# A change to a kernel

A Trainium2 kernel in raw Bass. Each change is traced through the code before it is run; then its result is given, and at the end why.

## The inputs

From the reference program:

~~~python
kernel_name = 'mk_gnn_ffn_d1_gnn_r8_351ed9'
~~~

The reference program's inputs, by name, type and shape:

~~~text
x: float32 [6250, 256]
src: int32 [206250]
dst: int32 [206250]
L0_gnn_W: float32 [4, 256, 64]
L0_gnn_a_src: float32 [4, 64]
L0_gnn_a_dst: float32 [4, 64]
L0_ffn_gate_w: float32 [256, 16]
L0_ffn_gate_b: float32 [16]
L0_ffn_w1: float32 [16, 256, 512]
L0_ffn_b1: float32 [16, 512]
L0_ffn_w2: float32 [16, 512, 256]
L0_ffn_b2: float32 [16, 256]
L0_ffn_gamma: float32 [256]
L0_ffn_beta: float32 [256]
~~~

## The kernel

This version passes the check below. Parts that the changes do not touch are left out, as marked.

~~~python
import math
from contextlib import ExitStack
import concourse.bass as bass
from concourse import mybir
F32 = mybir.dt.float32
I32 = mybir.dt.int32
BF16 = mybir.dt.bfloat16
ALU = mybir.AluOpType
ACT = mybir.ActivationFunctionType
AX = mybir.AxisListType
P = 128
G = 4
# ... lines 13 to 24 left out
RMAX = bass.bass_isa.ReduceOp.max
# ... lines 26 to 29 left out
SOON = AHEAD + 1
SLACK = 4
HAND_ROWS = (4, 3)
# ... lines 33 to 38 stand in the diff
    counted = rounds is None
    if counted:
        rounds = (count - head - tail) // unroll
    def peeled(i):
        for stage, lag in stages:
            if 0 <= i - lag and (not counted or i - lag < count):
                stage(i - lag, (i - lag) % unroll, (i - lag) // unroll)
    for i in range(head):
        peeled(i)
    if callable(rounds):
        rounds = rounds()
    with eng.Fori(0, rounds) as r:
        for u in range(unroll):
            for stage, lag in stages:
                at = head + u - lag
                stage(r * unroll + at, at % unroll, r + at // unroll)
    if counted:
        for i in range(head + rounds * unroll, count + last):
            peeled(i)
        return
    for i in range(last):
        for stage, lag in stages:
            if i < lag:
                at = head + i - lag
                stage(rounds * unroll + at, at % unroll, rounds + at // unroll)
# ... lines 64 to 72 left out
def early(item, depth):
    return isinstance(item, int) and item < depth
def gnn_moe_kernel(nc, E, x, x_turned, src_cols, dst_cols, dst_flat, dst_last, W, a_src, a_dst, gate_w, gate_b, w1, b1, w2, b2, gamma, beta, out):
    N, D = out.shape
    HEADS, DH = a_src.shape
    EXPERTS, _, F = w1.shape
    TOP = 2
    NT = -(-N // P)
    REST = N - (NT - 1) * P
    KD = D // P
    FC = F // P
    ROW = D + HEADS
# ... lines 85 to 89 left out
    FULL = E // (G * P)
    VISITS = FULL + NT
# ... lines 92 to 95 left out
    DR, NA = 4, AHEAD_TILES
    HEAD = (NA * P * TOP - EXPERTS * (P - 1)) // P // DR * DR
    MOST = (N * TOP + EXPERTS * (P - 1)) // P
    TILES = HEAD + -(-(MOST - HEAD) // DR) * DR
# ... lines 100 to 106 left out
    norm_rows = nc.dram_tensor("norm_rows", [NT * P, D], F32).ap()
    pair_rows = nc.dram_tensor("pair_rows", [(TOP * NT + TILES) * P, D], F32).ap()
    whole = ExitStack()
    def sem(name):
        return nc.alloc_semaphore(name=name)
    def sb(ctx, name, shape, dt=F32):
        return ctx.enter_context(nc.sbuf_tensor(name, shape, dt))
    def ps(ctx, name, shape=(P, 512)):
        return ctx.enter_context(nc.psum_tensor(name, list(shape), F32))
    def over(ap, shape):
        return ap.to_broadcast(shape)
    with whole:
# ... lines 119 to 123 left out
        slot_ends = sb(whole, "slot_ends", [P, TILES, 2], I32)
        tile_word = sb(whole, "tile_word", [1, TILES], I32)
        run_table = sb(whole, "run_table", [1, 2, 2 * EXPERTS], I32)
# ... lines 127 to 164 left out
        def bulk_rstd(step, stats, at, ready, kept=None):
# ... lines 166 to 173 left out
        def stepper(eng, semaphore, base=0):
            count = [0]
            def step(instruction):
                count[0] += 1
                instruction.then_inc(semaphore, 1)
                eng.wait_ge(semaphore, base + count[0])
            return step
        apart = sem("apart")
# ... lines 182 to 201 left out
        with ExitStack() as ctx:
# ... lines 203 to 230 left out
            block = ctx.enter_context(nc.Block())
# ... lines 232 to 234 left out
            def _(sp):
                sp.dma_start(wcat[:, :, 0:D], W).then_inc(a_w, 16)
                def load_rows(part):
# ... lines 238 to 240 left out
                    else:
                        for i, landed in enumerate(a_piece):
                            piece = slice(i * PIECE, (i + 1) * PIECE)
                            sp.dma_start(xs[:, piece, :], x[:, piece, :]).then_inc(landed, 16)
# ... lines 245 to 258 left out
                for t in range(NT):
                    sp.wait_ge(a_z, t + 1)
                    sp.dma_start(z_table[t * P:(t + 1) * P, :], z_out[:, t % ZR, 0:ROW]).then_inc(a_store[t % ZR], 16)
# ... lines 262 to 280 left out
            def _(act):
# ... lines 282 to 297 left out
                def copy_z(t, s, r):
# ... lines 299 to 305 left out
                    nc.scalar.activation(z_out[:, s % ZR, :], psZ[s % 4][:, 0:D + 2 * HEADS], ACT.Copy,
                                         scale=rstd[:, bass.ds(t, 1)]).then_inc(a_z, 1)
                pipeline(act, NT, PART, PART, [(next_root, 0), (copy_z, 0), (zero_sums, 0)], tail=PART + 1)
            @block.gpsimd
            def _(pool):
# ... lines 311 to 328 left out
                def arrive(part):
                    pool.wait_ge(a_x[part], 16)
                    pool.sem_inc(a_arrived, 1)
                def arrive_turned(pieces):
                    for i in pieces:
                        pool.wait_ge(a_xT[i], 16)
                        pool.sem_inc(a_turned, 1)
                for landed in a_piece[1:]:
                    pool.wait_ge(landed, 16)
# ... lines 338 to 353 left out
            def _(dve):
# ... lines 355 to 372 left out
                def tile_stats(t, s, r):
                    nc.vector.bn_stats(stats[:, bass.ds(t, 1), :].rearrange("p o s -> p (o s)"),
                                       xs[:, bass.ds(t, 1), :].rearrange("p o c -> p (o c)")).then_inc(a_stats, 1)
# ... lines 376 to 417 left out
                def aside(t, s, r):
# ... lines 419 to 427 left out
                    if t == TABLES + 3:
# ... lines 429 to 434 left out
                        nc.vector.tensor_scalar(below[:, 0, 0:VISITS], iota_w[:, 0:VISITS], thr[:, 2:3], None, ALU.is_ge).then_inc(a_ge, 1)
# ... lines 436 to 480 left out
            def _(pe):
# ... lines 482 to 486 left out
                def aside(t, s, r):
                    if not isinstance(t, int):
                        return
                    if t == TABLES + 2:
                        pe.wait_ge(a_b1, 16)
                        nc.tensor.transpose(psW[:, 0:EXPERTS * FC], b1_sb[:, :], ident[0:EXPERTS * FC, 0:EXPERTS * FC]).then_inc(a_b1_ps, 1)
# ... lines 493 to 495 left out
                    if t == TABLES + 4:
                        pe.wait_ge(a_ge, 2)
                        nc.tensor.matmul(psA[1][:, 0:VISITS], ones[0:NT, :], below[0:NT, 0, 0:VISITS], start=True, stop=True).then_inc(a_cnt, 1)
                        nc.tensor.matmul(psA[2][:, 0:GROUPS], ones[0:NT, :], below[0:NT, 1, 0:GROUPS], start=True, stop=True).then_inc(a_cnt, 1)
                        nc.tensor.matmul(psA[0][:, 0:1], ones[0:NT, :], thr[0:NT, 4:5], start=True, stop=True).then_inc(a_cnt, 1)
                def project(t, s, r):
                    if early(t, 1):
                        pe.wait_ge(a_centred, KD)
# ... lines 504 to 518 left out
        b_over = sem("b_over"); b_go = sem("b_go")
# ... lines 520 to 526 left out
        b_astep = sem("b_astep"); b_asquare = sem("b_asquare"); b_ahot = sem("b_ahot")
        b_msg = sem("b_msg"); b_sum = sem("b_sum"); b_acc = sem("b_acc"); b_es = sem("b_es")
        b_fstep = sem("b_fstep"); b_reset = sem("b_reset"); b_rden = sem("b_rden"); b_scaled = sem("b_scaled"); b_added = sem("b_added")
        b_stats = sem("b_stats"); b_var = sem("b_var")
        b_root = sem("b_root"); b_ready = sem("b_ready"); b_xn = sem("b_xn"); b_xT_ps = sem("b_xT_ps"); b_xT = sem("b_xT")
        b_log_ps = sem("b_log_ps"); b_log = sem("b_log"); b_saved = [sem(f"b_saved{i}") for i in range(2)]
# ... lines 533 to 547 left out
        XN = 2
# ... lines 549 to 555 left out
        assert sorted(one.num for one in PER_PASS) == list(range(b_pstep.num, b_saved[-1].num + 1))
# ... lines 557 to 574 left out
        assert NA in [tiles.stop for tiles in CHOSEN]
# ... lines 576 to 581 left out
        A_LIST = A_PAST + 8 * PIECES + 7
        A_STEPS = A_LIST + TOP * NA + 2
# ... lines 584 to 591 left out
        with ExitStack() as ctx:
# ... lines 593 to 619 left out
            xn = sb(ctx, "xnb", [P, XN, D])
            xnT = sb(ctx, "xnTb", [P, XN, D])
            taken_a = sb(ctx, "taken_a", [P, EXPERTS, NA], BF16)
            cum_a = sb(ctx, "cum_a", [P, 1 + EXPERTS * NA], BF16)
            upto = sb(ctx, "upto", [P, 1 + EXPERTS])
            before_a, through_a = (cum_a[:, lo:lo + EXPERTS * NA].rearrange("p (e t) -> p e t", e=EXPERTS) for lo in range(2))
            small_i = sb(ctx, "small_i", [P, 2, EXPERTS], I32)
            own_a = sb(ctx, "own_a", [P, 2, EXPERTS, PIECE_TILES])
            slot_ai = sb(ctx, "slot_ai", [P, 2, TOP, NA], I32)
            low_a = sb(ctx, "low_a", [P, 3, P])
            high_a = sb(ctx, "high_a", [P, 3, CA + EXPERTS])
            parts_a = sb(ctx, "parts_a", [P, 2, TOP, NA])
            slot_a = parts_a[:, 0, :, :]
            HI, LO = range(2)
            def aside_of(s):
                return psM[s % 2][:, ROW:2 * D]
            END, HAS, TURN, COUNT, FIRST, LIMIT, LEFT, BASE, BEYOND, NTH = range(10)
# ... lines 637 to 645 stand in the diff
                        return sum(G - (h in BY_HAND) for h in range(s, upto, RING))
                    def relay(g, s, r):
                        sp.wait_ge(b_landed[s], 16 * (k * gathered(s, GROUPS) + gathered(s, g + 1)))
# ... lines 649 to 651 left out
                    def load_pair(g, at):
                        sp.dma_start(dst_bc[:, 2 * at:2 * at + 2, :].rearrange("p o f -> p (o f)"),
                                     over(dst_rows[bass.ds(g * (G * P), 2 * G * P)].unsqueeze(0), [P, 2 * G * P])).then_inc(b_dst[at], 16)
                    def replace_pair(g, at):
                        done = sp.value_load(group_free[:, g + 1 - ROWS + RING:g + 2 - ROWS + RING], min_val=1, max_val=VISITS)
# ... lines 657 to 661 left out
                    def fetch_row(m, p):
                        chunk = HAND_GROUPS[m] * G + G - 1
                        row = sp.value_load(src_idx[p:p + 1, chunk:chunk + 1]).with_bounds(min_val=0, max_val=NT * P - 1)
                        sp.dma_start(side[p:p + 1, m % 2, :], z_table[bass.ds(row, 1), :]).then_inc(b_side[m % 2], 16)
# ... lines 666 to 691 left out
                    for done, total in ((b_group, GROUPS), (b_rows, PAIRS), (b_S, VISITS), (b_ST, VISITS), (b_dest, VISITS), (b_estep, 4 * VISITS),
                                        (b_arg, VISITS), (b_p, VISITS), (b_msg, VISITS + 1), (b_sum, VISITS), (b_acc, VISITS), (b_es, VISITS),
                                        (b_astep, A_STEPS), (b_asquare, TOP * NA), (b_ahot, TOP * NA), (b_fstep, FIN_STEPS), (b_reset, NT), (b_rden, NB), (b_scaled, NT), (b_added, NT), (b_stats, NT), (b_var, len(SPANS)),
                                        (b_root, len(SPANS)), (b_ready, len(SPANS)), (b_xn, NT), (b_xT_ps, NT), (b_xT, NT), (b_log_ps, NT), (b_log, NT),
                                        *((b_saved[i], 16 * len(range(i, NT, XN))) for i in range(XN)), (b_pstep, PASS_STEPS), (b_nodes, 1)):
                        sp.wait_ge(done, total)
                    sp.wait_ge(b_over, 4 * k + 4)
                    sp.sem_inc(apart, 1)
                    sp.sem_clear(range(b_pstep.num, b_saved[-1].num + 1))
                    sp.sem_inc(b_go, 1)
            @block.gpsimd
# ... lines 703 to 708 stand in the diff
                        pool.sem_inc(apart, 1)
                        for c in range(G - 1 if g in BY_HAND else G):
                            at = src_idx[:, g * G + c:g * G + c + 1]
                            nc.gpsimd.indirect_dma_start(ring[:, s, c, :], None, z_table,
                                                         bass.IndirectOffsetOnAxis(ap=at, axis=0)).then_inc(b_landed[s], 16)
# ... lines 714 to 721 stand in the diff
                step(nc.vector.tensor_copy(nodes[:, :, 0:HEADS], esed[:, :, HEADS:SH]))
                step(nc.vector.tensor_copy(passes_left[:, 0:1], npass_i[:, :]))
# ... lines 724 to 729 stand in the diff
                        made[0] += 1
                        instruction.then_inc(b_pstep, 1)
                        dve.wait_ge(b_pstep, made[0])
                    den = acc[:, :, D:ROW]
# ... lines 734 to 750 left out
                    dve.sem_inc(apart, 1)
                    def make_ST(v, s, r):
# ... lines 753 to 760 left out
                        nc.vector.tensor_scalar(ST[:, s % MR, :], dst_bc[:, bass.ds(slot, 1), :].rearrange("p o f -> p (o f)"), iota_p[:, 0:1], None, ALU.is_equal).then_inc(b_ST, 1)
# ... lines 762 to 767 left out
                    def e_sum(v, s, r):
                        dve.wait_ge(b_dest, min(v + BANKED - s % BANKED, VISITS))
# ... lines 770 to 807 left out
                    def finish(i):
                        for n, tiles in enumerate(BATCHES):
                            at = slice(tiles.start, tiles.stop)
                            if i == CLOSES[n]:
                                dve.wait_ge(b_acc, DUE[tiles.stop - 1])
# ... lines 813 to 815 left out
                        if i + 1 in WEIGHED:
                            t, _ = WEIGHED[i + 1]
                            dve.wait_ge(b_scaled, t + 1)
# ... lines 819 to 821 left out
                        for p, batches in enumerate(SPANS):
# ... lines 823 to 827 left out
                            if i == ADDED[batches[-1]] + 2:
# ... lines 829 to 832 left out
                                dve.sem_inc(b_ready, 1)
                        if i - 2 in NORMED:
                            t, _ = NORMED[i - 2]
                            dve.wait_ge(b_log_ps, t + 1)
                            nc.vector.tensor_tensor(logits[:, t - CHOSEN_OF[t].start, :], psL, gate_row[:, :], ALU.add).then_inc(b_log, 1)
                        for lot in range(LOTS):
                            if i - 2 - lot in NORMED:
                                t, _ = NORMED[i - 2 - lot]
                                if t == CHOSEN_OF[t][-1]:
                                    dve.wait_ge(b_log, t + 1)
# ... lines 843 to 848 left out
                    def ahead(i):
# ... lines 850 to 852 left out
                        if i == AT:
# ... lines 854 to 858 left out
                            nc.vector.tensor_tensor(taken_a[:, :, :], *(hot[:, k, 0:NA, :].rearrange("p t e -> p e t") for k in range(TOP)), ALU.add).then_inc(b_astep, 1)
# ... lines 860 to 950 left out
                        if i == ON_TABLE:
                            in_turn()
                            nc.vector.tensor_scalar(slot_ends[:, 0:HEAD, 1], listed[:, 0:HEAD], -1.0, None, ALU.add).then_inc(b_astep, 1)
                            in_turn()
                            nc.vector.tensor_scalar(slot_ends[:, 0:HEAD, 0], slot_ends[:, 0:HEAD, 1], TOP.bit_length() - 1, None, ALU.arith_shift_right).then_inc(b_astep, 1)
                            assert early_steps[0] == A_STEPS
                    def take_aside(i, beside):
# ... lines 958 to 968 left out
                        if i == ON_RUN:
# ... lines 970 to 977 left out
                            nc.vector.tensor_copy(run_table[:, :, 0:EXPERTS],
                                                  beside[0:1, 2 * HEAD:2 * HEAD + 2 * EXPERTS].rearrange("p (a n) -> p a n", a=2)).then_inc(b_astep, 1)
# ... lines 980 to 995 left out
                    def accumulate(v, s, r):
                        if isinstance(v, int) and v + MSG_TO_ACC >= VISITS:
                            tile = dve.value_load(visit_tile[0:1, v:v + 1], min_val=0, max_val=NT - 1)
                        else:
                            tile = ((word[0] >> (RING.bit_length() - 1)) & (TILE_SPAN - 1)).with_bounds(min_val=0, max_val=NT - 1)
                        dve.wait_ge(b_sum, v + 1)
                        if not early(v, 1):
                            dve.wait_ge(b_acc, v)
                        dve.wait_ge(b_reset, min(v, NT - 1) + 1)
                        if v + SUMMED in WEIGHED:
                            dve.wait_ge(b_scaled, WEIGHED[v + SUMMED][0] + 1)
                        take_aside(v + SUMMED - 1, aside_of(s))
                        at = acc[:, bass.ds(tile, 1), :].rearrange("p o c -> p (o c)")
                        nc.vector.tensor_tensor(at, at, psM[s % 2][:, 0:ROW], ALU.add).then_inc(b_acc, 1)
                    written_out(VISITS, SR, [(e_sum, AHEAD), (look_up, AHEAD + 1), (e_add, AHEAD), (make_ST, 0), (e_lrelu, AHEAD),
                                                       (accumulate, AHEAD + 1 + MSG_TO_ACC), (e_shift, AHEAD), (one_hot, AHEAD + 1),
                                                       (e_clamp, AHEAD), (message, AHEAD + 1), (finish, None), (ahead, None)], steps=FINISH)
# ... lines 1013 to 1023 stand in the diff
                        if not early(v, 2):
                            act.wait_ge(b_msg, v)
                        nc.scalar.activation(psP[s % 2][:, G * HEADS:G * HEADS + G], dst_col[:, bass.ds(group * G, G)], ACT.Identity,
                                             bias=visit_base[:, v:v + 1])
                    def open_group(v, s, r):
                        group = act.value_load(visit_group[:, v:v + 1], min_val=0, max_val=GROUPS - 1)
# ... lines 1030 to 1032 left out
                        if not early(v, 4):
                            act.wait_ge(b_arg, v - 3)
                        nc.scalar.copy(es_edge[:, s % 4, :, :],
                                       ring[:, bass.ds(slot, 1), :, D:ROW].rearrange("p o g h -> p (o g) h")).then_inc(b_es, 1)
                    def exponent(v, s, r):
                        act.wait_ge(b_arg, v + 1)
                        if not early(v, MR):
                            act.wait_ge(b_sum, v - MR + 1)
                        nc.scalar.activation(msg[:, s % MR, :, D:ROW], earg[:, s % 4, 0, :].rearrange("p (g h) -> p g h", g=G),
                                             ACT.Exp)
                        nc.scalar.activation(psP[s % 2][:, 0:G * HEADS], earg[:, s % 4, 0, :], ACT.Exp).then_inc(b_p, 1)
                    def finish(i):
# ... lines 1045 to 1050 left out
                        if i in WEIGHED:
                            t, n = WEIGHED[i]
                            act.wait_ge(b_rden, n + 1)
                            act.wait_ge(b_acc, min(i - SUMMED, VISITS))
# ... lines 1055 to 1059 left out
                            last.then_inc(b_scaled, 1)
# ... lines 1061 to 1065 left out
                        if i in NORMED:
                            t, p = NORMED[i]
                            act.wait_ge(b_ready, p + 1)
                            if t >= XN:
                                act.wait_ge(b_xT_ps, t - XN + 1)
                                act.wait_ge(b_saved[t % XN], 16 * (t // XN))
                            nc.scalar.activation(xn[:, t % XN, :], xs[:, t, :], ACT.Identity, bias=shift[:, t:t + 1], scale=rstd[:, t:t + 1]).then_inc(b_xn, 1)
                        if i - 1 in NORMED:
                            t, _ = NORMED[i - 1]
                            act.wait_ge(b_xn, t + 1)
                            act.dma_start(norm_rows[t * P:(t + 1) * P, :], xn[:, t % XN, :]).then_inc(b_saved[t % XN], 16)
                        if i - 3 in NORMED:
                            t, _ = NORMED[i - 3]
                            act.wait_ge(b_xT_ps, t + 1)
                            if t >= XN:
                                act.wait_ge(b_log_ps, t - XN + 1)
                            nc.scalar.copy(xnT[:, t % XN, :], psT[:, 0:D]).then_inc(b_xT, 1)
                    def ahead(i):
                        u = i - 3 - ON_LISTS
                        if not 0 <= u < TOP * NA:
# ... lines 1086 to 1092 left out
                        nc.scalar.activation(low, iota_f[:, :], ACT.Square, bias=parts_a[:, LO, k, t:t + 1])
                        nc.scalar.activation(high, iota_f[:, 0:CA + EXPERTS], ACT.Square, bias=parts_a[:, HI, k, t:t + 1]).then_inc(b_asquare, 1)
                        act.wait_ge(b_asquare, u + 1)
# ... lines 1096 to 1107 stand in the diff
                        tile = pe.value_load(visit_tile[0:1, v:v + 1], min_val=0, max_val=NT - 1)
                        pe.wait_ge(b_ST, v + 1)
                        if s % BANKED == 0 and not early(v, SR):
                            pe.wait_ge(b_arg, v - SR + BANKED)
                        for c in range(G):
                            last = nc.tensor.matmul(dest_of(s)[:, c * THIRDS * SH:(c + 1) * THIRDS * SH], ST[:, s % MR, c * P:(c + 1) * P],
                                                    node_thirds[:, bass.ds(tile, 1), :, :].rearrange("p o k c -> p (o k c)"),
                                                    start=True, stop=True)
                        last.then_inc(b_dest, 1)
                    def aside(i, beside):
                        if i == ON_SMALL:
                            pe.wait_ge(b_astep, A_CUM)
                            nc.tensor.matmul(beside[:, 0:EXPERTS], ones_h[:, :], through_a[:, :, NA - 1], start=True, stop=True)
# ... lines 1121 to 1136 left out
                    def weigh(v, s, r):
                        pe.wait_ge(b_msg, v + 2)
                        pe.wait_ge(b_S, v + 1)
                        if not early(v, 2):
                            pe.wait_ge(b_acc, v - 1)
                        aside(v + SUMMED - 1, aside_of(s))
                        for c in range(G):
                            last = nc.tensor.matmul(psM[s % 2][:, 0:ROW], S[:, s % MR, c, :], msg[:, s % MR, c, :],
                                                    start=c == 0, stop=c == G - 1)
                        last.then_inc(b_sum, 1)
                    def finish(i):
                        if i in NORMED:
                            t, _ = NORMED[i]
                            pe.wait_ge(b_xT, t + 1)
                            for c in range(KD):
                                last = nc.tensor.matmul(psL, xnT[:, t % XN, c * P:(c + 1) * P], gate[:, c, :],
                                                        start=c == 0, stop=c == KD - 1)
                            last.then_inc(b_log_ps, 1)
                        if i + 1 in NORMED:
                            t, _ = NORMED[i + 1]
                            pe.wait_ge(b_xn, t + 1)
                            if t:
                                pe.wait_ge(b_log, t)
                            for c in range(KD):
# ... lines 1161 to 1173 stand in the diff
                          w1[bass.ds(e, 1)].rearrange("o (c p) f -> p (o c) f", p=P)).then_inc(d_w, 16)
            eng.dma_start(w_all[:, s, KD * F:].rearrange("p (c f) -> p c f", f=D),
                          w2[bass.ds(e, 1)].rearrange("o (c p) f -> p (o c) f", p=P)).then_inc(d_w, 16)
# ... lines 1177 to 1183 stand in the diff
        R_SHARE = R_CUM + 3
        R_SMALL = R_SHARE + 18
        R_OWN = R_SMALL + 2 + 3
        R_TURN = R_OWN + 1
        AT_RANK, AT_RUNS, AT_MERGE, AT_LISTS = 7, 14, 18, 21
        assert AT_LISTS + NR + 2 <= HEAD - 2
        d_w1 = sem("d_w1"); d_b2 = [sem(f"d_b2{i}") for i in range(DR)]
        d_rows = [sem(f"d_rows{i}") for i in range(DR)]
# ... lines 1192 to 1202 stand in the diff
            hid = sb(ctx, "hid", [P, 2, FC, P])
            y_sb = sb(ctx, "y_sb", [P, DR, D])
            taken_r = sb(ctx, "taken_r", [P, NR, EXPERTS], BF16)
# ... lines 1206 to 1219 left out
            slot_ri = sb(ctx, "slot_ri", [P, 3, TOP, NR], I32)
            parts_r = sb(ctx, "parts_r", [P, 2, TOP, NR])
            low_r = sb(ctx, "low_r", [P, 2, TOP, P], BF16)
# ... lines 1223 to 1229 stand in the diff
            run_ps, sum_ps, table_ps = (psR[0:1, RUNS + lo:RUNS + hi] for lo, hi in ((0, LATE), (LATE, 2 * LATE), (2 * LATE, 2 * LATE + 2 * EXPERTS)))
            list_ps, merge_ps, turn_ps = psB[:, 0:2 * LATE], psB[:, 2 * LATE:3 * LATE], psB[0:EXPERTS, 3 * LATE:3 * LATE + P]
            assert RUNS + 2 * LATE + 2 * EXPERTS <= 2 * D and 3 * LATE + P <= 2 * D
            ALL, HAS, TURN, FIRST, COUNT, END, OFFSET, NTH = range(8)
            A_END, A_HAS, A_LEFT, A_NTH = 0, 1, 6, 9
            psX = [ps(ctx, f"psXd{i}") for i in range(2)]
            psH = [ps(ctx, f"psHd{i}") for i in range(2)]
# ... lines 1237 to 1248 stand in the diff
                    load_run(sp, e, n % WIN)
# ... lines 1250 to 1276 stand in the diff
                def transpose(j, s, r):
                    pe.wait_ge(d_rows[s], 16 * (r + 1))
                    if not early(j, 2):
                        pe.wait_ge(d_xT, j - 1)
                    for c in range(KD):
                        last = nc.tensor.transpose(psX[s % 2][:, c * P:(c + 1) * P], rows_sb[:, s, c * P:(c + 1) * P], ident[:, :])
                    last.then_inc(d_xT_ps, 1)
                def up(j, s, r):
                    pe.wait_ge(d_w1, j + 1)
                    pe.wait_ge(d_xT, j + 1)
                    if not early(j, 2):
                        pe.wait_ge(d_hid, j - 1)
                    for f in range(FC):
                        for c in range(KD):
                            last = nc.tensor.matmul(psH[s % 2][:, f * P:(f + 1) * P], w1_sb[:, s % 2, c, f * P:(f + 1) * P],
                                                    xT[:, s % 2, c, :], start=c == 0, stop=c == KD - 1)
# ... lines 1293 to 1303 left out
                def route(j, s, r):
                    if not isinstance(j, int) or j >= HEAD:
                        return
                    if j == AT_RANK:
                        pe.wait_ge(c_vstep, R_CUM)
                        nc.tensor.matmul(count_ps, ones_h[:, :], cum_r[:, NR, :], start=True, stop=True)
                        nc.tensor.matmul(rank_ps, strict_h[:, :], taken_r[:, :, :].rearrange("p t e -> p (t e)"), start=True, stop=False)
                        nc.tensor.matmul(rank_ps, ones_h[:, :], cum_r[:, 0:NR, :].rearrange("p t e -> p (t e)"), start=False, stop=True).then_inc(c_ps, 1)
                    if j == AT_RUNS:
                        pe.wait_ge(c_vstep, R_SMALL)
# ... lines 1314 to 1319 left out
                        nc.tensor.transpose(turn_ps, listed[:, CA:CA + EXPERTS], ident[:, :]).then_inc(c_ps, 1)
                    if j == AT_MERGE:
                        pe.wait_ge(c_vstep, R_TURN)
                        nc.tensor.matmul(merge_ps, left_r[:, :], first_r[:, :], start=True, stop=True).then_inc(c_ps, 1)
                    if 0 <= j + 1 - AT_LISTS < NR:
                        u = j + 1 - AT_LISTS
                        pe.wait_ge(c_hot, u + 1)
# ... lines 1327 to 1329 left out
                        last.then_inc(c_put, 1)
                pipeline(pe, None, DR, HEAD, [(transpose, 0), (up, 1), (down, 2), (route, 0)], rounds=lambda: load_rounds(pe))
            @block.scalar
            def _(act):
                def copy_w1(j, s, r):
# ... lines 1335 to 1337 left out
                    act.wait_ge(d_w, run * 32 + 32)
                    if not early(j, 2):
                        act.wait_ge(d_up, j - 1)
                    nc.scalar.copy(w1_sb[:, s % 2, :, :].rearrange("p c f -> p (c f)"),
                                   w_all[:, bass.ds(slot, 1), 0:KD * F].rearrange("p o f -> p (o f)")).then_inc(d_w1, 1)
                    if not early(j, DR):
                        act.wait_ge(d_y, j - DR + 2)
                    act.dma_start(b2_sb[:, s, :], over(b2[bass.ds(e, 1), :], [P, D])).then_inc(d_b2[s], 16)
                def relu(j, s, r):
                    e = act.value_load(tile_word[0:1, bass.ds(j, 1)], min_val=0, max_val=2 * EXPERTS * EXPERTS - 1) & (EXPERTS - 1)
                    act.wait_ge(d_up, j + 1)
                    if not early(j, 2):
                        act.wait_ge(d_down, j - 1)
                    for f in range(FC):
                        last = nc.scalar.activation(hid[:, s % 2, f, :], psH[s % 2][:, f * P:(f + 1) * P], ACT.Relu,
                                                    bias=b1T[:, bass.ds(e, 1), f:f + 1].rearrange("p o f -> p (o f)"))
                    last.then_inc(d_hid, 1)
                def gaps(j, s, r):
                    if isinstance(j, int) and j == 2:
                        act.wait_ge(c_vstep, R_GAP)
                        nc.scalar.activation(gap[:, 1, :], gap[:, 0, :], ACT.Exp).then_inc(c_exp, 1)
# ... lines 1359 to 1369 stand in the diff
                def copy_xT(j, s, r):
                    dve.wait_ge(d_xT_ps, j + 1)
                    if not early(j, 2):
                        dve.wait_ge(d_up, j - 1)
                    nc.vector.tensor_copy(xT[:, s % 2, :, :].rearrange("p c t -> p (c t)"), psX[s % 2][:, 0:D]).then_inc(d_xT, 1)
                def add_row(j, s, r):
                    dve.wait_ge(d_b2[s], 16 * (r + 1))
                    dve.wait_ge(d_xT_ps, j + 1)
                    nc.vector.tensor_tensor(b2_sb[:, s, :], b2_sb[:, s, :], rows_sb[:, s, :], ALU.add).then_inc(d_base, 1)
                def add_b2(j, s, r):
# ... lines 1380 to 1382 left out
                def add_beta(j, s, r):
                    if isinstance(j, int) and j < HEAD:
                        lo, hi = (NT * at // HEAD for at in (j, j + 1))
# ... lines 1386 to 1388 left out
                def step(instruction):
                    steps[0] += 1
                    instruction.then_inc(c_vstep, 1)
                    dve.wait_ge(c_vstep, steps[0])
                def route(j, s, r):
# ... lines 1394 to 1405 left out
                    if j == 9:
                        dve.wait_ge(c_exp, 1)
# ... lines 1408 to 1411 left out
                    if j == 11:
                        dve.wait_ge(c_ps, 1)
# ... lines 1414 to 1443 left out
                    if j == 17:
                        dve.wait_ge(c_ps, 2)
# ... lines 1446 to 1450 left out
                    if j == 18:
# ... lines 1452 to 1459 left out
                        ends, experts = run_table[:, 0, EXPERTS:2 * EXPERTS], run_table[:, 1, EXPERTS:2 * EXPERTS]
# ... lines 1461 to 1463 left out
                        dve.sem_inc(c_table, 1)
# ... lines 1465 to 1474 left out
                    if 0 <= j - AT_LISTS < NR:
                        u = j - AT_LISTS
                        if u >= 2:
                            dve.wait_ge(c_put, u - 1)
                        for k in range(TOP):
                            lo, hi = (parts_r[:, a, k, u:u + 1] for a in range(2))
                            nc.vector.tensor_scalar(low_r[:, u % 2, k, :], iota_h[:, :], lo, None, ALU.is_equal)
                            nc.vector.tensor_scalar(high_r[:, u % 2, k, 0, :], iota_h[:, HEAD:TILES], hi, val[:, k, 0:1], ALU.is_equal, ALU.mult)
                            last = nc.vector.tensor_scalar(high_r[:, u % 2, k, 1, :], iota_h[:, HEAD:TILES], hi, float(NA + u), ALU.is_equal, ALU.mult)
                        last.then_inc(c_hot, 1)
                    value, spare = found[:, 0, :], found[:, 1, :]
                    if j == HEAD - 2:
                        dve.wait_ge(c_put, NR)
                        dve.wait_ge(c_ps, 3)
# ... lines 1489 to 1492 left out
                        step(nc.vector.tensor_tensor(value[:, 0:CA - HEAD], value[:, 0:CA - HEAD], listed[:, HEAD:CA], ALU.add))
                    if j == HEAD - 1:
                        step(nc.vector.tensor_scalar(spare, value, 0.0, None, ALU.is_equal))
                        step(nc.vector.tensor_tensor(spare, spare, found[:, 2, :], ALU.mult))
                        step(nc.vector.scalar_tensor_tensor(out=slot_ends[:, HEAD:TILES, 1], in0=value, scalar=-1.0, in1=spare, op0=ALU.add, op1=ALU.add))
                        step(nc.vector.tensor_scalar(found_i[:, :], value, -1.0, 0.0, ALU.add, ALU.max))
# ... lines 1499 to 1505 stand in the diff
        e_got = [sem(f"e_got{i}") for i in range(ER)]
        e_diag = sem("e_diag"); e_diag2 = sem("e_diag2"); e_unit = sem("e_unit"); e_ps = sem("e_ps"); e_sum = sem("e_sum"); e_fin = sem("e_fin"); e_var = sem("e_var"); e_root = sem("e_root")
        e_y = sem("e_y"); e_out = [sem(f"e_out{i}") for i in range(ER)]
        with ExitStack() as ctx:
# ... lines 1510 to 1514 left out
            @block.scalar
            def _(act):
# ... lines 1517 to 1519 left out
                def spread_shares(t, s, r):
                    if not early(t, DG):
                        act.wait_ge(e_ps, t - DG + 1)
                    nc.scalar.activation(diag[:, s % DG, 0, :], ident[:, :], ACT.Copy, scale=share[:, 0, bass.ds(t, 1)]).then_inc(e_diag, 1)
# ... lines 1524 to 1543 left out
            def _(dve):
# ... lines 1545 to 1547 left out
                def variance(t, s, r):
                    dve.wait_ge(e_sum, t + 1)
                    dve.sem_inc(apart, 1)
# ... lines 1551 to 1562 left out
            def _(pool):
                def spread_second(t, s, r):
                    if not early(t, DG):
                        pool.wait_ge(e_ps, t - DG + 1)
                    nc.gpsimd.tensor_tensor(diag[:, s % DG, 1, :], ident[:, :], over(share[:, 1, bass.ds(t, 1)], [P, P]), ALU.mult).then_inc(e_diag2, 1)
                def finish(t, s, r):
                    pool.wait_ge(e_unit, t + 1)
                    nc.gpsimd.tensor_tensor(y[:, s, :], y[:, s, :], xs[:, bass.ds(t, 1), :].rearrange("p o c -> p (o c)"), ALU.add).then_inc(e_y, 1)
# ... lines 1571 to 1573 left out
            def _(sp):
                def load(t, s, r):
# ... lines 1576 to 1580 left out
                    else:
                        sp.dma_start(got[:, s, 0:TOP, :], pairs[bass.ds(t * P, P), :, :]).then_inc(e_got[s], 16)
                def store(t, s, r):
# ... lines 1584 to 1587 left out
                    else:
                        sp.dma_start(out[bass.ds(t * P, P), :], y[:, s, :]).then_inc(e_out[s], 16)
# ... lines 1590 to 1596 left out
def kernel(**inputs):
# ... lines 1598 to 1604 left out
    rows = _np.zeros((tiles * P, d), _np.float32)
    rows[:n] = inputs["x"]
    rows = rows.reshape(tiles, P, d)
# ... lines 1608 to 1632 left out
~~~

## The check

Each version is built for the chip and then run in the instruction-level simulator with its race detector on. The run must end, and the outputs must be finite and agree with the reference within bounds. A version can fail by a data race, a semaphore race, a deadlock, NaN or inf, wrong values, a read of memory that it has not written, or a refusal by the build. The simulator fills memory that was never written with NaN and refuses most reads of bytes that still belong to an earlier tile.

## Change 1, to the kernel above

~~~diff
--- before.py
+++ after.py
@@ -33,6 +33,7 @@
 LADDER = 4
 AHEAD_TILES = 30
 WIN = 8
+FIRST_RUNS = 2
 def pipeline(eng, count, unroll, head, stages, tail=0, rounds=None):
     last = max(lag for _, lag in stages)
     head = -(-head // unroll) * unroll
@@ -637,9 +638,10 @@
             turns_a = sb(ctx, "turns_a", [EXPERTS, EXPERTS])
             def dest_of(s):
                 return psE[s // BANKED][:, (s % BANKED) * G * THIRDS * SH:(s % BANKED + 1) * G * THIRDS * SH]
-            block = ctx.enter_context(nc.Block())
+            block = whole.enter_context(nc.Block())
             @block.sync
             def _(sp):
+                sp.sem_inc(b_go, 1)
                 npass = sp.value_load(npass_i[0:1, 0:1], min_val=1, max_val=PASSES_MAX)
                 with sp.Fori(0, npass) as k:
                     def gathered(s, upto):
@@ -703,6 +705,8 @@
             def _(pool):
                 npass = pool.value_load(npass_i[0:1, 0:1], min_val=1, max_val=PASSES_MAX)
                 with pool.Fori(0, npass) as k:
+                    pool.wait_ge(b_go, k + 1)
+                    pool.sem_inc(apart, 1)
                     def gather(g, s, r):
                         done = pool.value_load(group_free[:, bass.ds(g, 1)], min_val=0, max_val=VISITS)
                         pool.wait_ge(b_msg, done + 1)
@@ -714,8 +718,11 @@
                     for g in range(GROUPS):
                         gather(g, g % RING, g // RING)
                     pool.drain()
+                    pool.wait_ge(b_astep, A_STEPS)
+                    pool.wait_ge(b_scaled, NA)
+                    for i in range(XN):
+                        pool.wait_ge(b_saved[i], 16 * len(range(i, NA, XN)))
                     pool.sem_inc(b_over, 1)
-                    pool.wait_ge(b_go, k + 1)
             @block.vector
             def _(dve):
                 step = stepper(dve, b_vstep)
@@ -724,6 +731,8 @@
                 step(nc.vector.tensor_copy(reverse[:, :], reverse_i[:, :]))
                 npass = dve.value_load(npass_i[0:1, 0:1], min_val=1, max_val=PASSES_MAX)
                 with dve.Fori(0, npass) as k:
+                    dve.wait_ge(b_go, k + 1)
+                    dve.sem_inc(apart, 1)
                     dve.sem_inc(b_msg, 1)
                     made = [0]
                     def pass_step(instruction):
@@ -1013,11 +1022,12 @@
                     dve.wait_ge(b_acc, VISITS)
                     dve.wait_ge(b_fstep, FIN_STEPS)
                     dve.sem_inc(b_over, 1)
-                    dve.wait_ge(b_go, k + 1)
             @block.scalar
             def _(act):
                 npass = act.value_load(npass_i[0:1, 0:1], min_val=1, max_val=PASSES_MAX)
                 with act.Fori(0, npass) as k:
+                    act.wait_ge(b_go, k + 1)
+                    act.sem_inc(apart, 1)
                     held = []
                     def locate(v, s, r):
                         group = held.pop(0)
@@ -1096,12 +1106,14 @@
                         nc.scalar.activation(low, low, ACT.Relu, bias=ones[:, 0:1], scale=-1.0)
                         nc.scalar.activation(high, high, ACT.Relu, bias=val[:, k, t:t + 1], scale=val_neg[:, k, t:t + 1]).then_inc(b_ahot, 1)
                     written_out(VISITS, SR, [(open_group, AHEAD + 2), (locate, AHEAD + 3), (exponent, AHEAD + 3), (finish, None), (ahead, None)], steps=FINISH)
+                    act.wait_ge(b_acc, VISITS)
                     act.sem_inc(b_over, 1)
-                    act.wait_ge(b_go, k + 1)
             @block.tensor
             def _(pe):
                 npass = pe.value_load(npass_i[0:1, 0:1], min_val=1, max_val=PASSES_MAX)
                 with pe.Fori(0, npass) as k:
+                    pe.wait_ge(b_go, k + 1)
+                    pe.sem_inc(apart, 1)
                     pe.wait_ge(b_nodes, 1)
                     pe.sem_inc(apart, 1)
                     def destination(v, s, r):
@@ -1161,13 +1173,16 @@
                                 last = nc.tensor.transpose(psT[:, c * P:(c + 1) * P], xn[:, t % XN, c * P:(c + 1) * P], ident[:, :])
                             last.then_inc(b_xT_ps, 1)
                     written_out(VISITS, SR, [(destination, 0), (weigh, AHEAD + 1), (finish, None)], steps=FINISH)
+                    pe.wait_ge(b_log, NT)
                     pe.sem_inc(b_over, 1)
-                    pe.wait_ge(b_go, k + 1)
         graph.close()
         sums.close()
         EXPERT_BYTES = 4 * (KD * F + FC * D)
-        w_all = nc.alloc_sbuf_tensor_at("w_all", [P, WIN, KD * F + FC * D], F32,
-                                        offset=(nc.sbuf_usable_end - WIN * EXPERT_BYTES) // 32 * 32)
+        assert 4 * (DR * D + 2 * KD * F) + FIRST_RUNS * EXPERT_BYTES <= 4 * NA * ROW
+        experts = whole.enter_context(ExitStack())
+        rows_sb = sb(experts, "rows_sb", [P, DR, D])
+        w1_sb = sb(experts, "w1_sb", [P, 2, KD, F])
+        w_all = sb(experts, "w_all", [P, WIN, KD * F + FC * D])
         d_w = sem("d_w")
         def load_run(eng, e, s):
             eng.dma_start(w_all[:, s, 0:KD * F].rearrange("p (c f) -> p c f", f=F),
@@ -1177,7 +1192,7 @@
         def load_rounds(eng):
             eng.wait_ge(c_routed, 1)
             return eng.value_load(tile_rounds[0:1, 0:1], min_val=1, max_val=(TILES - HEAD) // DR)
-        c_vstep = sem("c_vstep"); c_exp = sem("c_exp"); c_ps = sem("c_ps"); c_hot = sem("c_hot"); c_put = sem("c_put"); c_table = sem("c_table"); c_routed = sem("c_routed")
+        c_vstep = sem("c_vstep"); c_exp = sem("c_exp"); c_ps = sem("c_ps"); c_hot = sem("c_hot"); c_put = sem("c_put"); d_edges = sem("d_edges"); c_table = sem("c_table"); c_routed = sem("c_routed")
         NR = NT - NA
         R_GAP = 1
         R_CUM = R_GAP + 3 + NR
@@ -1192,11 +1207,8 @@
         d_stored = [sem(f"d_stored{i}") for i in range(DR)]; d_src = sem("d_src"); d_dst = sem("d_dst")
         d_xT_ps = sem("d_xT_ps"); d_xT = sem("d_xT"); d_up = sem("d_up"); d_hid = sem("d_hid")
         d_down = sem("d_down"); d_y = sem("d_y"); d_done = sem("d_done"); d_base = sem("d_base");
-        block = whole.enter_context(nc.Block())
         with ExitStack() as ctx:
-            w1_sb = sb(ctx, "w1_sb", [P, 2, KD, F])
             b2_sb = sb(ctx, "b2_sb", [P, DR, D])
-            rows_sb = sb(ctx, "rows_sb", [P, DR, D])
             src_sb = sb(ctx, "src_sb", [P, DR, 1], I32)
             dst_sb = sb(ctx, "dst_sb", [P, DR, 1], I32)
             xT = sb(ctx, "xT", [P, 2, KD, P])
@@ -1223,7 +1235,6 @@
             high_r = sb(ctx, "high_r", [P, 2, TOP, 2, LATE], BF16)
             found = sb(ctx, "found", [P, 3, LATE])
             found_i = sb(ctx, "found_i", [P, LATE], I32)
-            assert nc.sbuf_bytes_remaining >= WIN * EXPERT_BYTES + 32
             psR = ps(ctx, "psRd"); psB = ps(ctx, "psBd")
             RUNS = (NR + 1) * EXPERTS
             rank_ps, count_ps = psR[:, 0:NR * EXPERTS], psR[:, NR * EXPERTS:RUNS]
@@ -1237,12 +1248,12 @@
             psY = [ps(ctx, f"psYd{i}") for i in range(2)]
             @block.sync
             def _(sp):
-                for n in range(2 * EXPERTS):
+                sp.sem_inc(d_edges, 1)
+                for n in range(FIRST_RUNS, 2 * EXPERTS):
                     if n == EXPERTS:
                         sp.wait_ge(c_table, 1)
                     e = sp.value_load(run_table[0:1, 1, n:n + 1], min_val=0, max_val=EXPERTS - 1)
-                    if n:
-                        sp.wait_ge(d_w, 32 * n)
+                    sp.wait_ge(d_w, 32 * n)
                     if n >= WIN:
                         done = sp.value_load(run_table[0:1, 0, n - WIN:n - WIN + 1], min_val=0, max_val=TILES)
                         sp.wait_ge(d_y, done + 1)
@@ -1250,27 +1261,37 @@
                 sp.wait_ge(d_w, 32 * 2 * EXPERTS)
             @block.gpsimd
             def _(pool):
+                PUT = DR + 2
                 def fetch(j, s, r):
                     if not early(j, DR):
                         pool.wait_ge(d_base, j - DR + 1)
-                    pool.wait_ge(d_src, j + 1)
+                    at = slot_ends[:, j, 0:1] if early(j, HEAD) else src_sb[:, s, :]
+                    if not early(j, HEAD):
+                        pool.wait_ge(d_src, j - HEAD + 1)
                     pool.sem_inc(apart, 1)
-                    nc.gpsimd.indirect_dma_start(rows_sb[:, s, :], None, norm_rows,
-                                                 bass.IndirectOffsetOnAxis(ap=src_sb[:, s, :], axis=0)).then_inc(d_rows[s], 16)
+                    rows = norm_rows[0:NA * P, :] if early(j, HEAD) else norm_rows
+                    nc.gpsimd.indirect_dma_start(rows_sb[:, s, :], None, rows,
+                                                 bass.IndirectOffsetOnAxis(ap=at, axis=0)).then_inc(d_rows[s], 16)
                 def put(j, s, r):
                     pool.wait_ge(d_y, j + 2)
-                    pool.wait_ge(d_dst, j + 1)
+                    at = slot_ends[:, j, 1:2] if early(j, HEAD - PUT) else dst_sb[:, s, :]
+                    if not early(j, HEAD - PUT):
+                        pool.wait_ge(d_dst, j - (HEAD - PUT) + 1)
                     pool.sem_inc(apart, 1)
-                    nc.gpsimd.indirect_dma_start(pair_rows, bass.IndirectOffsetOnAxis(ap=dst_sb[:, s, :], axis=0),
+                    nc.gpsimd.indirect_dma_start(pair_rows, bass.IndirectOffsetOnAxis(ap=at, axis=0),
                                                  y_sb[:, s, :], None).then_inc(d_stored[s], 16)
                 held = []
                 def pool_rounds():
+                    pool.wait_ge(d_edges, 1)
                     held.append(load_rounds(pool))
                     return held[0]
-                pipeline(pool, None, DR, HEAD, [(fetch, 0), (put, DR + 2)], rounds=pool_rounds)
+                for n in range(FIRST_RUNS):
+                    load_run(pool, pool.value_load(run_table[0:1, 1, n:n + 1], min_val=0, max_val=EXPERTS - 1), n)
+                pipeline(pool, None, DR, HEAD, [(fetch, 0), (put, PUT)], rounds=pool_rounds)
                 rounds = held[0]
                 for s in range(DR):
                     pool.wait_ge(d_stored[s], rounds * 16 + 16 * (HEAD // DR))
+                pool.wait_ge(d_w, 32 * 2 * EXPERTS)
                 pool.sem_inc(d_done, 1)
             @block.tensor
             def _(pe):
@@ -1359,11 +1380,16 @@
                 pipeline(act, None, DR, HEAD, [(copy_w1, 0), (relu, 2), (gaps, 0)], rounds=lambda: load_rounds(act))
             @block.vector
             def _(dve):
+                PUT = DR + 2
                 def copy_src(j, s, r):
+                    if early(j, HEAD):
+                        return
                     if not early(j, DR):
                         dve.wait_ge(d_rows[s], 16 * r)
                     nc.vector.tensor_copy(src_sb[:, s, :], slot_ends[:, bass.ds(j, 1), 0]).then_inc(d_src, 1)
                 def copy_dst(j, s, r):
+                    if early(j, HEAD - PUT):
+                        return
                     if not early(j, DR):
                         dve.wait_ge(d_stored[s], 16 * r)
                     nc.vector.tensor_copy(dst_sb[:, s, :], slot_ends[:, bass.ds(j, 1), 1]).then_inc(d_dst, 1)
@@ -1499,7 +1525,7 @@
                         step(nc.vector.tensor_scalar(slot_ends[:, HEAD:TILES, 0], found_i[:, :], TOP.bit_length() - 1, None, ALU.arith_shift_right))
                         dve.sem_inc(c_routed, 1)
                 dve.sem_inc(d_y, 1)
-                pipeline(dve, None, DR, HEAD, [(copy_src, 0), (copy_xT, 3), (add_row, 4), (copy_dst, 6), (add_b2, 6), (add_beta, 0), (route, 0)],
+                pipeline(dve, None, DR, HEAD, [(copy_src, 0), (copy_xT, 3), (add_row, 4), (copy_dst, PUT), (add_b2, 6), (add_beta, 0), (route, 0)],
                          rounds=lambda: load_rounds(dve))
         ER, DG = 16, 8
         EVEN = REST // 16 * 16
~~~

### Trace

1. Hunks in order.
 - `FIRST_RUNS = 2`: a constant.
 - The graph phase's Block moves onto `whole`; `sp.sem_inc(b_go, 1)` precedes the pass loop.
 - Pool, DVE, ACT and PE wait `b_go >= k + 1` at the head of a pass and no longer at its end. New end waits: Pool on `b_astep`, `b_scaled`, `b_saved`; ACT on `b_acc`; PE on `b_log`.
 - `rows_sb`, `w1_sb`, `w_all` become stack tensors in `experts`; the fixed top placement of `w_all` and its space assert go.
 - `d_edges` is added; the expert phase's own Block is removed.
 - SP loads runs from 2 on and signals `d_edges`; Pool loads runs 0 and 1.
 - `fetch` and `put` take offsets straight from `slot_ends` for early tiles; `copy_src` and `copy_dst` skip those; Pool waits for the full `d_w` before `d_done`.

2. `b_go` arithmetic. SP adds 1 before the loop, so pass 0's `wait_ge(b_go, 1)` is met. At the end of pass k SP waits `b_over >= 4 * k + 4`, clears, and raises `b_go` to k + 2, which is what pass k + 1 waits for. A middle pass, k = 1, waits 2, reached only after the clear of pass 0. After the last pass nobody waits on `b_go`, so engines run into the expert code while SP may still be clearing. Can the clear hit a live wait? Every engine's waits on per-pass semaphores come before its own `sem_inc(b_over, 1)`, and SP needs all four. The clear is ordered.

3. Pool's new end waits. `b_saved[i]` waits for 16 * 15 with NA = 30 and XN = 2. Could a later tile's increments fill the count? ACT, before reusing a slot, runs `act.wait_ge(b_saved[t % XN], 16 * (t // XN))`, so one DMA per semaphore is in flight. The value 240 means the first 15 stores have landed. This closes.

4. Early fetches. `norm_rows[0:NA * P, :]` covers exactly the rows whose stores step 3 awaited. `slot_ends[:, j, 0:1]` for j < HEAD is written by the last counted step before `assert early_steps[0] == A_STEPS`, and Pool waited `b_astep >= A_STEPS`. The offsets are I32 columns, as `src_sb` was. At j = HEAD the wait is `d_src >= 1`, the first increment of the shortened `copy_src`. For `put`, tile HEAD - 6 waits `d_dst >= 1`; DVE skips below HEAD - PUT with PUT = 6 as well. The counts agree.

5. Space under the first loads. The assert requires `rows_sb`, `w1_sb` and two expert slots to fit in the first NA tiles of `acc`, on the view that these tensors start where `acc` started; the allocation lines of `acc` are left out. Those tiles are dead to ACT after `b_scaled >= NA`. DVE's later add, of what ACT scaled from them and not of the tiles themselves, precedes the statistics, `b_ready`, `xn` and the store that Pool awaited. This part closes. Slots 2 to 7 are loaded by SP, which is past `b_over`, so every engine has finished.

6. ACT's early writes. `act.dma_start(b2_sb...)` for j = 0 follows only ACT's own end waits and the `d_w` wait, while DVE may still be choosing for the last tiles. Which old buffer lies under `b2_sb` is left out, so this stays open and is not counted.

7. PE end: `pe.wait_ge(b_log, NT)` means DVE has read the last `psL`, after its `psM` reads in program order. The new `psX` writes also wait for `d_rows`. No PSUM conflict is visible.

8. The moved loads. Before, SP ran `if n: sp.wait_ge(d_w, 32 * n)` ahead of each run, so run 1 was issued only once run 0's two DMAs had brought `d_w` to 32. Now SP starts at n = 2 with `sp.wait_ge(d_w, 64)`, which needs all four of Pool's DMAs. Is there an equal wait on Pool between n = 0 and n = 1? The loop is `for n in range(FIRST_RUNS): load_run(pool, pool.value_load(...), n)`, and `load_run` holds only two `dma_start(...).then_inc(d_w, 16)`. No wait on `d_w` stands there. Four DMAs, worth 64 in total on one semaphore, are in flight together.

9. Who waits on the intermediate value? ACT's `copy_w1` runs `act.wait_ge(d_w, run * 32 + 32)` and then copies `w_all[:, slot, 0:KD * F]` into `w1_sb`. For the first tile, run = 0 gives a threshold of 32. Increments that may meet it: run 0's w1 and w2 (32), or run 0's w2 and run 1's w1, or 32 of the 64 single engine completions in any mix. The Trainium skill's page on DMA and descriptors says that the engines finish independently, that two DMAs in flight on one semaphore let a wait pass before the earlier has fully landed, and that nothing orders DMAs across the 16 engines. Issuing both from Pool does not restore the order.

10. Does something else hold ACT until run 1 is complete? The waits printed before the copy are this `d_w` one and, from j = 2, `d_up`. Pool's own `fetch` follows the loads with no `d_w` wait, and Pool's wait for the full `d_w` comes only at its end. Nothing closes the gap. For run 1 the threshold is 64 and SP issues run 2 only after 64, so from there on the count is sound. The ambiguity is confined to the 32 threshold, but it exists on every run of the kernel.

11. `d_edges`: SP raises it after its last clear, Pool waits for 1 in `pool_rounds` after the head. One increment, one value; this is ordered.

12. Weighing. The `b_go` rotation, the end waits and the shifted `d_src` and `d_dst` counts hold. The overlay under `b2_sb` is only possible. The definite fault is the threshold 32 on `d_w`, which increments of run 0 or run 1 can satisfy. It stands in the first expert tile, before any result. The forecast is a semaphore race; the unordered read of `w_all` slot 0 is its data-race face and ranks second.

Verdict before the run: it fails with a semaphore race (chance of passing: 10 in 100).

### Result

The version failed with a semaphore race.

~~~text
SemaphoreRace: Activation (I-90397) waits for semaphore $148 d_w >= 32, which can be met by Pool (I-86782) (incremented it to 16), Pool (I-86783) (incremented it to 32) and also by Pool (I-86797) (incremented it to 48), Pool (I-86798) (incremented it to 64): on hardware the wait may pass after either.
~~~

## Trying a fix

Steps 8 to 10 found this: run 0's increments to 16 and 32 (I-86782, I-86783) and run 1's to 48 and 64 (I-86797, I-86798) are in flight together, while Activation's `copy_w1` (I-90397) waits for `d_w >= 32`. Pool needs the lost wait between the runs.

~~~diff
--- before.py
+++ after.py
@@ -1287,4 +1287,6 @@
                     return held[0]
                 for n in range(FIRST_RUNS):
+                    if n:
+                        pool.wait_ge(d_w, 32 * n)
                     load_run(pool, pool.value_load(run_table[0:1, 1, n:n + 1], min_val=0, max_val=EXPERTS - 1), n)
                 pipeline(pool, None, DR, HEAD, [(fetch, 0), (put, PUT)], rounds=pool_rounds)
~~~

With `pool.wait_ge(d_w, 32)` before run 1, its increments come after both that the threshold 32 counts; SP already holds run 2 behind 64. No total changes, and run 0 needs nothing from later code, so no deadlock follows. The main risk is a second fault hidden so far: memory reused under `b2_sb`, which ACT writes after only its own end waits and the `d_w` wait, as step 6 left open. A pass is likelier than not. Chance of passing: 70 in 100.

The patched version stopped with an error in the simulator.

~~~text
RuntimeError: Attempt to update semaphore #148 d_w but it's being used by a software dma
~~~

### A second try, on top of the first

The first race is gone; its cause holds, and another fault of the change now shows. The message says that semaphore #148 `d_w` is updated while a software DMA uses it. `load_run` puts `then_inc(d_w, 16)` on every load: the change issues runs 0 and 1 from Pool, which is SWDGE, and runs 2 on from SP, which is HWDGE. The update refused is likely SP's; the message names no instruction. Each kind of DMA needs its own semaphore, but `copy_w1` picks its threshold from a run number known only at run time. So `d_first` counts Pool's DMAs, `d_w` counts SP's 32 per run from run 2, and a third, `d_run`, counts landed runs through `sem_inc` alone. It then replaces `d_w` in `copy_w1` and in Pool's end wait.

~~~diff
--- before.py
+++ after.py
@@ -1184,10 +1184,10 @@
         w1_sb = sb(experts, "w1_sb", [P, 2, KD, F])
         w_all = sb(experts, "w_all", [P, WIN, KD * F + FC * D])
-        d_w = sem("d_w")
-        def load_run(eng, e, s):
+        d_w = sem("d_w"); d_first = sem("d_first"); d_run = sem("d_run")
+        def load_run(eng, e, s, landed):
             eng.dma_start(w_all[:, s, 0:KD * F].rearrange("p (c f) -> p c f", f=F),
-                          w1[bass.ds(e, 1)].rearrange("o (c p) f -> p (o c) f", p=P)).then_inc(d_w, 16)
+                          w1[bass.ds(e, 1)].rearrange("o (c p) f -> p (o c) f", p=P)).then_inc(landed, 16)
             eng.dma_start(w_all[:, s, KD * F:].rearrange("p (c f) -> p c f", f=D),
-                          w2[bass.ds(e, 1)].rearrange("o (c p) f -> p (o c) f", p=P)).then_inc(d_w, 16)
+                          w2[bass.ds(e, 1)].rearrange("o (c p) f -> p (o c) f", p=P)).then_inc(landed, 16)
         def load_rounds(eng):
             eng.wait_ge(c_routed, 1)
@@ -1250,14 +1250,18 @@
             def _(sp):
                 sp.sem_inc(d_edges, 1)
+                sp.wait_ge(d_run, FIRST_RUNS)
                 for n in range(FIRST_RUNS, 2 * EXPERTS):
+                    if n > FIRST_RUNS:
+                        sp.wait_ge(d_w, 32 * (n - FIRST_RUNS))
+                        sp.sem_inc(d_run, 1)
                     if n == EXPERTS:
                         sp.wait_ge(c_table, 1)
                     e = sp.value_load(run_table[0:1, 1, n:n + 1], min_val=0, max_val=EXPERTS - 1)
-                    sp.wait_ge(d_w, 32 * n)
                     if n >= WIN:
                         done = sp.value_load(run_table[0:1, 0, n - WIN:n - WIN + 1], min_val=0, max_val=TILES)
                         sp.wait_ge(d_y, done + 1)
-                    load_run(sp, e, n % WIN)
-                sp.wait_ge(d_w, 32 * 2 * EXPERTS)
+                    load_run(sp, e, n % WIN, d_w)
+                sp.wait_ge(d_w, 32 * (2 * EXPERTS - FIRST_RUNS))
+                sp.sem_inc(d_run, 1)
             @block.gpsimd
             def _(pool):
@@ -1287,12 +1291,12 @@
                     return held[0]
                 for n in range(FIRST_RUNS):
-                    if n:
-                        pool.wait_ge(d_w, 32 * n)
-                    load_run(pool, pool.value_load(run_table[0:1, 1, n:n + 1], min_val=0, max_val=EXPERTS - 1), n)
+                    load_run(pool, pool.value_load(run_table[0:1, 1, n:n + 1], min_val=0, max_val=EXPERTS - 1), n, d_first)
+                    pool.wait_ge(d_first, 32 * (n + 1))
+                    pool.sem_inc(d_run, 1)
                 pipeline(pool, None, DR, HEAD, [(fetch, 0), (put, PUT)], rounds=pool_rounds)
                 rounds = held[0]
                 for s in range(DR):
                     pool.wait_ge(d_stored[s], rounds * 16 + 16 * (HEAD // DR))
-                pool.wait_ge(d_w, 32 * 2 * EXPERTS)
+                pool.wait_ge(d_run, 2 * EXPERTS)
                 pool.sem_inc(d_done, 1)
             @block.tensor
@@ -1359,5 +1363,5 @@
                     run = word >> EXPERTS.bit_length() - 1
                     e, slot = word & (EXPERTS - 1), run & (WIN - 1)
-                    act.wait_ge(d_w, run * 32 + 32)
+                    act.wait_ge(d_run, run + 1)
                     if not early(j, 2):
                         act.wait_ge(d_up, j - 1)
~~~

Pool raises `d_run` to 2, SP waits for that and adds one per landed run, up to `2 * EXPERTS`, so the increments are ordered. SP announces run n - 1 before it can block on `c_table` or `d_y`, so no tile waits for a withheld announcement. Risks are a left-out use of `d_w` and the open overlay under `b2_sb`, which the simulator may reach only now. A pass is somewhat likelier than not. Chance of passing: 66 in 100.

The patched version passed the check.

The run confirms both repairs together: the wait between Pool's two loads, and semaphores split by kind of DMA. The patched version was not run on a chip. The patch cures the race, and also adds more order than needed: Pool waits for run 0 and then run 1 before its first `fetch`, so those loads overlap neither each other nor the fetches. The early loads themselves are kept. No run tested the four hunks of this last patch singly.

## Why change 1 failed

What protected these lines before the change was SP's `sp.wait_ge(d_w, 32 * n)` ahead of each run after the first: a threshold on a cumulative count names a run only if the next run's increments come after those that the threshold counts, or after the wait itself. The rule comes from the race message and from the Trainium skill's DMA page: two DMAs in flight that share a semaphore let a wait pass before the earlier has landed, as observed on trn2. A chip could copy `w_all` slot 0 into `w1_sb` partly unloaded; not run there.

The second fault has its own rule, inferred from the second message, which names neither the refused instruction nor its kind: the simulator refuses another kind of update to a semaphore that a software DMA uses. The version with the kinds split passed, which agrees with it. Before the change every load on `d_w` came from SP, so one kind alone updated it. With the first race closed, Pool's loads and SP's still shared it. A count that spans both kinds can be passed on by `sem_inc` to a semaphore that no DMA updates, once each load has landed, as the last patch does.

The trace in hindsight. Steps 8 and 9 decided the first fault. Step 10 is right about the printed waits, but its "Nothing closes the gap" goes beyond them, because lines at the top of `copy_w1` are left out; the message shows that nothing there closed the gap. Its "from there on the count is sound" holds for the arithmetic alone: step 8 set Pool's and SP's loads side by side on `d_w`, and no step asked whether a software and a hardware DMA may share a semaphore. That fault showed in the second run. Step 6 rests on left-out lines too; the patched version leaves the `b2_sb` lines it names unchanged, and passing there settles nothing about the chip. Step 5 rests on the unseen place of `acc`. The counts recomputed hold: 16 * 15 = 240, 4 * 16 = 64, PUT = 6.

To carry over. When loads counted on one cumulative semaphore move to another engine, check that the wait which kept the next load from being issued before the last had landed moves with them, or that the next load is ordered after the wait that reads the count; issuing them in order from one engine does not replace either. Check too that software and hardware DMAs do not end up on one semaphore.
